# A change to a kernel

A Trainium2 kernel in raw Bass. Each change is traced through the code before it is run; then its result is given, and at the end why.

## The inputs

The reference program's inputs, by name, type and shape:

~~~text
x: float32 [32, 128, 256]
ctx_1024: float32 [32, 128, 256]
mask_BxS2_bf1: bool [32, 128]
L0_attn_w_ln1: float32 [256]
L0_attn_w_ln2: float32 [256]
L0_attn_W_qkvz: float32 [256, 3072]
L0_attn_W_ba: float32 [256, 16]
L0_attn_conv_w: float32 [2048, 4]
L0_attn_dt_bias: float32 [8]
L0_attn_A_log: float32 [8]
L0_attn_gate_norm_w: float32 [128]
L0_attn_W_out: float32 [1024, 256]
L0_attn_W_router: float32 [256, 8]
L0_attn_W_gate_e: float32 [8, 256, 128]
L0_attn_W_up_e: float32 [8, 256, 128]
L0_attn_W_down_e: float32 [8, 128, 256]
L0_xattn_Wq: float32 [256, 256]
L0_xattn_bq: float32 [256]
L0_xattn_Wk: float32 [256, 256]
L0_xattn_bk: float32 [256]
L0_xattn_Wv: float32 [256, 256]
L0_xattn_bv: float32 [256]
L0_xattn_Wo: float32 [256, 256]
L0_xattn_bo: float32 [256]
L0_ffn_col_emb: float32 [16, 256]
L0_ffn_gate_w1: float32 [256, 128]
L0_ffn_gate_b1: float32 [128]
L0_ffn_gate_w2: float32 [128, 16]
L0_ffn_gate_b2: float32 [16]
L0_ffn_W_cols: float32 [16, 256, 64]
L0_ffn_b_cols: float32 [16, 64]
L0_ffn_proj_w: float32 [1024, 256]
L0_ffn_proj_b: float32 [256]
L0_ffn_ln_g: float32 [256]
L0_ffn_ln_b: float32 [256]
~~~

## The kernel

This version passes the check below. Parts that the changes do not touch are left out, as marked.

~~~python
from contextlib import ExitStack
import numpy as np
import concourse.bass as bass
import concourse.mybir as mybir
F32 = mybir.dt.float32
BF16 = mybir.dt.bfloat16
U8 = mybir.dt.uint8
U32 = mybir.dt.uint32
ALU = mybir.AluOpType
ACT = mybir.ActivationFunctionType
AX_X = mybir.AxisListType.X
P = 128
D = 256
KC = D // P
HK, HV = 4, 8
DK = 128
QK_BLOCKS = 2 * HK
CONV_BLOCKS = QK_BLOCKS + HV
TAPS = 4
CONV_DIM = CONV_BLOCKS * P
NEXP = 8
NH, HD = 16, 16
NCOL = 16
# ... lines 24 to 28 left out
FILL = 1e8 * HD ** 0.5
# ... lines 30 to 36 left out
CONST_COLS = _at
# ... lines 38 to 57 left out
def spread():
    return ((np.arange(NCOL)[:, None] == np.arange(8 * P)[None, :] // 64) * 1.0).astype(np.float32)
class Signal:
    def __init__(self, ctx, nc, name, per=1):
        self.sem = ctx.enter_context(nc.semaphore(name))
        self.per = per
    def __call__(self, n, c=None):
        c = self.per if c is None else c
        return (self.sem, n * self.per if c == self.per else n * self.per - (self.per - c))
# ... lines 67 to 89 stand in the diff
          wc_d, bc_d, wp_d, bp_d, lng_d, lnb_d, out_d):
    B = x_d.shape[0]
    with ExitStack() as ctx:
        def sb(name, shape, dt=F32):
            return ctx.enter_context(nc.sbuf_tensor(name, shape, dt))
        def sig(name, per=1):
            return Signal(ctx, nc, name, per)
        const = sb("const", [P, CONST_COLS])
        wqkvz = sb("wqkvz", [P, KC, CONV_DIM + HV * P])
        wba = sb("wba", [P, KC, 2 * HV])
        convw = sb("convw", [P, CONV_BLOCKS, TAPS])
        ln12 = sb("ln12", [P, 2, KC])
        lnrow = sb("lnrow", [P, 2 * KC, P])
        dtb = sb("dtb", [P, HV])
        negA = sb("negA", [P, HV])
        gnw = sb("gnw", [P, 1])
        wout = sb("wout", [P, HV, D])
        wr = sb("wr", [P, KC, NEXP])
        wg = sb("wg", [P, KC, NEXP * P])
        wu = sb("wu", [P, KC, NEXP * P])
        wd = sb("wd", [P, NEXP, D])
        wq = sb("wq", [P, KC, 2 * P])
        wk = sb("wk", [P, KC, 2 * P])
        wv = sb("wv", [P, KC, D])
        wo = sb("wo", [P, 2, D])
        bq = sb("bq", [P, 2])
        bk = sb("bk", [P, 2])
        rows = sb("rows", [P, 5, D])
        BV, BO, BP, LG, LB = range(5)
        ce_stat = sb("ce_stat", [NCOL, 4])
        cenT = sb("cenT", [P, KC, NCOL])
        w1 = sb("w1", [P, KC, P])
        b1 = sb("b1", [P, 1])
        w2 = sb("w2", [P, NCOL])
        b2 = sb("b2", [P, NCOL])
        wc = sb("wc", [P, KC, NCOL * 64])
        bc = sb("bc", [P, 8])
        wp = sb("wp", [P, 8, D])
        ident_bf = sb("ident_bf", [P, P], BF16)
        below_bf = sb("below_bf", [P, 4 * P], BF16)
        spread_bf = sb("spread_bf", [P, 8 * P], BF16)
        ones = sb("ones", [P, 32])
        nhalf = sb("nhalf", [P, NCOL])
# ... lines 133 to 136 left out
        xin = sb("xin", [P, D])
        xres = sb("xres", [P, D])
        junk_a = sb("junk_a", [P, D])
# ... lines 140 to 172 left out
        core = u
# ... lines 174 to 183 left out
        junk_b = junk_a
# ... lines 185 to 212 left out
        spread_in = flat[0:NCOL, 0:8, :].rearrange("p a f -> p (a f)")
# ... lines 214 to 221 left out
        lg = sb("lg", [P, 8, NCOL])
        LBIAS, LTANH, LSIG, LOGIT, LTE, LNUM, LDEN, LEXP = range(8)
        lrec = sb("lrec", [P, NCOL])
# ... lines 225 to 228 left out
        wT = sb("wT", [P, P], BF16)
        y3p = sb("y3p", [P, D])
        y3 = sb("y3", [P, D])
        y3g = x2
        y4 = sb("y4", [P, D])
        yout = sb("yout", [P, D])
        ce, ce_junk, cen = yout[0:NCOL, :], junk_b[0:NCOL, :], y4[0:NCOL, :]
        A = [ctx.enter_context(nc.psum_tensor(f"bank_a{i}", [P, 512], F32)) for i in range(4)]
        Bk = [ctx.enter_context(nc.psum_tensor(f"bank_b{i}", [P, 512], F32)) for i in range(4)]
        DOWN = (1, 1, 2, 2, 3, 3, 0, 0)
        GROUPS = ((3, HK), (0, 0), (2, 2 * HK), (1, 3 * HK))
        A_LEVEL = (A[0], A[3])
        TOP, BOT = slice(0, 64), slice(64, P)
# ... lines 242 to 248 stand in the diff
        prep = sig("prep")
        filled = sig("filled")
        ce_sumsq, alog_exp, ce_rnorm, cen_ok = sig("ce_sumsq"), sig("alog_exp"), sig("ce_rnorm", 2), sig("cen_ok")
        ce_ps = sig("ce_ps")
        x_loaded, c_loaded, m_loaded = sig("x_loaded", 16), sig("c_loaded", 16), sig("m_loaded", 16)
        stored = sig("stored", 16)
        pe_passed, dve_passed, pool_passed = sig("pe_passed"), sig("dve_passed"), sig("pool_passed")
        x_sumsq, x_rstd, x_res, x_norm = sig("x_sumsq"), sig("x_rstd", 2), sig("x_res"), sig("x_norm")
# ... lines 257 to 285 left out
        sum_ps, pv_ps, rsum_ok, ao_ok, xo_ps = sig("sum_ps"), sig("pv_ps"), sig("rsum_ok"), sig("ao_ok"), sig("xo_ps")
        y2b_ok, rx_ok, y2T_ps, y2T_ok = sig("y2b_ok", 2), sig("rx_ok", 3), sig("y2T_ps"), sig("y2T_ok")
        hg_ps, hT_ok, c_ps, gc_ok, lg_ps = sig("hg_ps"), sig("hT_ok"), sig("c_ps", 2), sig("gc_ok", 2), sig("lg_ps")
# ... lines 289 to 296 stand in the diff
                   (rows[:, LB, :], lnb_d.partition_broadcast(P)), (b2[:, :], b2_d.partition_broadcast(P))]
        dense_wo = [(wo[32 * j + HD * c:32 * j + HD * c + HD, :, :], wo_d[32 * j:32 * j + HD, c:4:2, :])
# ... lines 299 to 310 stand in the diff
            return ap.unsqueeze(2).to_broadcast([ap.shape[0], ap.shape[1], n])
        block = ctx.enter_context(nc.Block())
        def run(steps, order, engine, before_b):
            plan = [(step.partition("@")[0], int(step.partition("@")[2] or dict(a=0, b=1, c=2)[step[0]])) for step in order]
            assert sorted(steps) == sorted(name for name, _ in plan)
# ... lines 316 to 323 left out
        def _(sp):
            def load_x(n):
                if not first(n):
                    sp.wait_ge(*x_norm(n - 1))
                    sp.wait_ge(*x_res(n - 1))
                sp.dma_start(xin[:, :], x_d[n - 1, :, :]).then_inc(x_loaded.sem, 16)
            def load_ctx(n):
                if not first(n):
                    sp.wait_ge(*cT_ps(n - 1))
                    sp.wait_ge(*madj_ok(n - 1))
                sp.dma_start(cin[:, :], ctx_d[n - 1, :, :]).then_inc(c_loaded.sem, 16)
                sp.dma_start(m_u8[:, :], mask_d[n - 1, :, :].broadcast_to([P, P])).then_inc(m_loaded.sem, 16)
            def store(n):
# ... lines 337 to 342 stand in the diff
                part = slice(512 * g, 512 * g + 512)
                sp.dma_start(wqkvz[:, :, part], wqkvz_d[:, :, part]).then_inc(wqkvz_in[g].sem, 16)
            for dst, src in loads_b:
                sp.dma_start(dst[:], src).then_inc(w_b.sem, 16)
            for dst, src in small_b + dense_wo + raw_qk:
                sp.dma_start(dst, src).then_inc(w_b.sem, 16)
            for dst, src in dense_b:
                sp.dma_start(dst, src, allow_slow_non_contiguous=True).then_inc(w_b.sem, 16)
# ... lines 351 to 362 left out
            sp.wait_ge(*stored(B))
        @block.tensor
        def _(pe):
            mm, tr = nc.tensor.matmul, nc.tensor.transpose
            def a_xT(n):
# ... lines 368 to 386 left out
            def zgate(n, half):
                if first(n):
                    pe.wait_ge(wqkvz_in[4 + half].sem, 16)
                pe.wait_ge(*tap_last(n, (8, 4)[half]))
                for c in range(KC):
                    o = CONV_DIM + 512 * half
                    last = mm(A[(0, 3)[half]][:, :], xnT[:, c, :], wqkvz[:, c, o:o + 512],
# ... lines 394 to 399 stand in the diff
                last.then_inc(ba_ps.sem, 1)
            def a_ss(n):
# ... lines 402 to 406 left out
            def a_st(n):
# ... lines 408 to 426 left out
            def a_kk(n):
# ... lines 428 to 433 left out
            def a_qk(n):
# ... lines 435 to 458 left out
            def a_pa(n):
# ... lines 460 to 464 left out
            def a_pb(n):
# ... lines 466 to 471 left out
            def a_mt(n):
# ... lines 473 to 510 left out
            def b_cT(n):
# ... lines 512 to 515 left out
            def b_v(n):
# ... lines 517 to 522 left out
            def b_x2T(n):
# ... lines 524 to 527 left out
            def b_router(n):
# ... lines 529 to 550 left out
            def b_k(n):
# ... lines 552 to 559 left out
            def b_y1T(n):
# ... lines 561 to 564 left out
            def b_q(n):
# ... lines 566 to 573 left out
            def c_s(n):
# ... lines 575 to 593 left out
            def c_R(n):
# ... lines 595 to 599 left out
            def c_pv(n):
# ... lines 601 to 608 left out
            def c_xo(n):
# ... lines 610 to 613 left out
            def c_y2T(n):
                pe.wait_ge(*c_yn(n, 1))
                for c in range(KC):
# ... lines 617 to 622 stand in the diff
                last.then_inc(hg_ps.sem, 1)
                for c in range(KC):
                    mm(Bk[1][:, 0:NCOL], y2T[:, c, :], cenT[:, c, :], start=(c == 0), stop=(c == KC - 1))
            def columns(n, half):
                for b in range(4):
                    o = (4 * half + b) * P
                    for c in range(KC):
                        last = mm(Bk[2 + half][:, b * P:(b + 1) * P], wc[:, c, o:o + P], y2T[:, c, :],
                                  start=(c == 0), stop=(c == KC - 1))
                last.then_inc(c_ps.sem, 1)
            def c_lg(n):
                pe.wait_ge(*hT_ok(n))
                mm(Bk[1][:, 32:32 + NCOL], hT[:, :], w2[:, :], start=True, stop=True).then_inc(lg_ps.sem, 1)
            def c_wT(n):
                pe.wait_ge(*lchain(n, 5))
                tr(Bk[0][:, 0:P], onehot[:, :], ident).then_inc(wT_ps.sem, 1)
            def c_spread(n):
                pe.wait_ge(*wT_ok(n))
                for half in range(2):
                    for b in range(4):
                        o = (4 * half + b) * P
                        last = mm(Bk[half][:, b * P:(b + 1) * P], spread_bf[:, o:o + P], wT[:, :], start=True, stop=True)
                    last.then_inc(wb_ps.sem, 1)
            def mix(n, half):
                pe.wait_ge(*gcw_ok(n, 1 + half))
                for b in range(4 * half, 4 * half + 4):
# ... lines 649 to 668 stand in the diff
                            ("b_dn", down), ("c_c", columns), ("c_pj", mix)):
                for half in range(2):
                    steps[f"{name}{half}"] = lambda n, f=f, half=half: f(n, half)
            for name, f in (("a_qkv", qkv), ("b_gu", gate_up), ("c_pT", prob_T)):
                for i in range(4):
                    steps[f"{name}{i}"] = lambda n, f=f, i=i: f(n, i)
            for name, count, f in (("a_la", 4, level_a), ("a_lb", 4, level_b)):
                for k in range(count):
                    for half in range(2):
                        steps[f"{name}{k}{half}"] = lambda n, f=f, k=k, half=half: f(n, k, half)
            run(steps, ORDER["pe"], pe, before_b)
        @block.scalar
        def _(act):
            fn = nc.scalar.activation
            def a_sum(n):
                act.wait_ge(*x_loaded(n))
                fn(junk_a[:, :], xin[:, :], ACT.Square, accum_out=st_a[:, 0:1]).then_inc(x_sumsq.sem, 1)
            def a_xT(n):
                act.wait_ge(*xnT_ps(n))
                fn(xnT[:, :, :], A[1][:, 0:D], ACT.Copy).then_inc(xnT_ok.sem, 1)
            def qkv(n, g):
                bank, block = GROUPS[g]
                act.wait_ge(*qkv_ps(n, g + 1))
                fn(ypad[:, block:block + 4, TAPS - 1:], quad(A[bank]), ACT.Copy).then_inc(y_ok.sem, 1)
# ... lines 693 to 696 left out
            def zgate(n, half):
# ... lines 698 to 700 left out
                fn(heads(zs, half), quad(A[(0, 3)[half]]), ACT.Silu).then_inc(zs_ok.sem, 1)
            def a_ba(n):
# ... lines 703 to 710 left out
            def a_sq(n):
# ... lines 712 to 715 left out
            def a_st(n):
                act.wait_ge(*ss_ps(n))
                fn(ssT, A[3][:, 0:2 * P].rearrange("p (e t) -> p e t", t=P), ACT.Copy).then_inc(ssT_ok.sem, 1)
            def a_ln(n):
                act.wait_ge(*gates(n, 4))
                fn(gate[:, EABS, :], gate[:, NABS, :], ACT.Exp).then_inc(eln.sem, 1)
                act.wait_ge(*eln(n, 1))
                fn(gate[:, LNP, :], gate[:, EABS, :], ACT.Ln, bias=ones[:, 0:1]).then_inc(eln.sem, 1)
            def exponents(n, half):
                act.wait_ge(*decay_ps(n, 1 + half))
                fn(heads(decay, half), quad(A[(0, 3)[half]]), ACT.Exp).then_inc(decay_ok.sem, 1)
            def a_zf(n):
# ... lines 728 to 731 left out
            def a_zo(n):
# ... lines 733 to 737 left out
            def a_mt(n):
                act.wait_ge(*carry_ps(n))
                fn(zfull[BOT, :, TOP], A[0][BOT, :].rearrange("p (h c) -> p h c", c=64), ACT.Copy, scale=-1.0).then_inc(carry_ok.sem, 1)
            def score_z(n, half):
                act.wait_ge(*sz_ps(n, 1 + half))
                fn(scoreT[TOP, 4 * half:4 * half + 4, :], quad(A[1 + half])[TOP, :, :], ACT.Copy).then_inc(sz_ok.sem, 1)
            def read(n, half):
                act.wait_ge(*o_ps(n, 1 + half))
                for h in range(4 * half, 4 * half + 4):
                    last = fn(junk_o[:, h, :], A[1 + half][:, (h % 4) * P:(h % 4 + 1) * P], ACT.Square,
# ... lines 748 to 753 stand in the diff
                act.wait_ge(*cT_ps(n))
                fn(cT[:, :, :], Bk[0][:, 0:D], ACT.Copy).then_inc(cT_ok.sem, 1)
            def b_sum(n):
                act.wait_ge(*h_ok(n))
                fn(junk_b[:, :], hmid[:, :], ACT.Square, accum_out=st_b[:, 0:1]).then_inc(h_sumsq.sem, 1)
            def b_x2T(n):
                act.wait_ge(*x2T_ps(n))
                fn(x2T[:, :, :], Bk[3][:, 0:D], ACT.Copy).then_inc(x2T_ok.sem, 1)
            def b_rl(n):
                act.wait_ge(*rl_ps(n))
                fn(rl[:, :], Bk[0][:, 0:NEXP], ACT.Copy).then_inc(rl_ok.sem, 1)
            def expert_silu(n, half):
                act.wait_ge(*gu_ps(n, 1 + 2 * half))
                fn(heads(sg, half), quad(Bk[(1, 3)[half]]), ACT.Silu).then_inc(sg_ok.sem, 1)
            def b_rt(n):
                act.wait_ge(*routing(n, 1))
                fn(rmix[:, 1:2], rmix[:, 0:1], ACT.Tanh, scale=0.5).then_inc(rtanh.sem, 1)
            def b_y1T(n):
                act.wait_ge(*y1T_ps(n))
                fn(y1T[:, :, :], Bk[0][:, 0:D], ACT.Copy).then_inc(y1T_ok.sem, 1)
            def b_q(n):
# ... lines 775 to 785 left out
            def prob_T(n, i):
                act.wait_ge(*probT_ps(n, 2 * i + 1))
                fn(probT[:, 2 * i, :, :], quad(Bk[2 * i]), ACT.Copy).then_inc(pTa_ok.sem, 1)
            def c_R(n):
                act.wait_ge(*sum_ps(n))
                fn(rsum, Bk[1][:, 0:D].rearrange("p (a b) -> p a b", b=P), ACT.Copy).then_inc(rsum_ok.sem, 1)
            def a_seg(n):
# ... lines 793 to 796 left out
            def c_y2T(n):
                act.wait_ge(*y2T_ps(n))
                fn(y2T[:, :, :], Bk[3][:, 0:D], ACT.Copy).then_inc(y2T_ok.sem, 1)
            def c_h(n):
                act.wait_ge(*hg_ps(n))
                fn(hT[:, :], Bk[0][:, 0:P], ACT.Gelu, bias=b1[:, 0:1]).then_inc(hT_ok.sem, 1)
            def columns(n, half):
                act.wait_ge(*c_ps(n, 1 + half))
                for b in range(4):
                    last = fn(gc[:, 4 * half + b, :], Bk[2 + half][:, b * P:(b + 1) * P], ACT.Gelu,
                              bias=bc[:, 4 * half + b:4 * half + b + 1])
                last.then_inc(gc_ok.sem, 1)
            def c_lt(n):
                act.wait_ge(*lb_ok(n))
                fn(lg[:, LTANH, :], lg[:, LBIAS, :], ACT.Tanh, scale=0.5).then_inc(ltanh.sem, 1)
            def c_te(n):
                act.wait_ge(*lchain(n, 6))
                fn(lg[:, LTE, :], lg[:, LOGIT, :], ACT.Tanh, scale=0.5, bias=lsm[:, 1:2]).then_inc(ltanh.sem, 1)
            def c_wT(n):
                act.wait_ge(*wT_ps(n))
# ... lines 817 to 828 stand in the diff
                            ("b_oT", core_T), ("b_sg", expert_silu), ("c_pT", prob_T),
                            ("c_c", columns)):
                for half in range(2):
                    steps[f"{name}{half}"] = lambda n, f=f, half=half: f(n, half)
            for name, f in (("a_qkv", qkv), ("a_mix", silu), ("c_exp", exps)):
                for i in range(4):
                    steps[f"{name}{i}"] = lambda n, f=f, i=i: f(n, i)
            run(steps, ORDER["act"], act, before_b)
        @block.vector
        def _(dve):
            tt, ts, stt = nc.vector.tensor_tensor, nc.vector.tensor_scalar, nc.vector.scalar_tensor_tensor
            def a_xn(n):
                dve.wait_ge(*x_rstd(n))
                dve.wait_ge(*x_loaded(n))
                stt(xn[:, :], xin[:, :], st_a[:, 2:3], lnrow[:, 0:KC, :].rearrange("p c q -> p (c q)"), ALU.mult, ALU.mult).then_inc(x_norm.sem, 1)
            def taps(n, g, k):
                if k == 0:
                    dve.wait_ge(*y_ok(n, g + 1))
                for b in range(4):
# ... lines 848 to 852 left out
                    stt(acc[:, c, :], ypad[:, c, k:k + P], convw[:, c, k:k + 1], acc[:, c, :],
                        ALU.mult, ALU.add).then_inc(conv.sem, 1)
            def a_ss(n):
                dve.wait_ge(*st_ps(n))
                ts(sse[:, :].rearrange("p (q e) -> p q e", e=2),
                   A[3][:, 2 * P:4 * P].rearrange("p (e q r) -> p q e r", q=4, r=32)[:, :, :, 0], EPS_RMS, None, ALU.add).then_inc(sse_ok.sem, 1)
# ... lines 859 to 869 left out
            def a_lower(n):
# ... lines 871 to 873 left out
            def a_score(n):
                dve.wait_ge(*qk_ps(n))
                times_decay(scoreT, A[2]).then_inc(score_ok.sem, 1)
            def a_init(n):
# ... lines 878 to 905 left out
            def a_pa(n):
# ... lines 907 to 909 left out
            def a_low(n):
# ... lines 911 to 918 left out
            def b_hid(n):
# ... lines 920 to 930 left out
            def b_v(n):
# ... lines 932 to 937 left out
            def b_x2(n):
                dve.wait_ge(*h_rstd(n))
                stt(x2[:, :], hmid[:, :], st_b[:, 2:3], lnrow[:, KC:2 * KC, :].rearrange("p c q -> p (c q)"), ALU.mult, ALU.mult).then_inc(x2_ok.sem, 1)
            def b_top(n):
# ... lines 942 to 964 left out
            def b_k(n):
# ... lines 966 to 971 left out
            def b_y1(n):
# ... lines 973 to 982 left out
            def c_rec(n):
# ... lines 984 to 989 left out
            def c_ao(n):
# ... lines 991 to 993 left out
            def c_sum2(n):
# ... lines 995 to 999 left out
            def c_y2(n):
                normalize(n, 1, y2, y2p).then_inc(c_yn.sem, 1)
            def c_lb(n):
                dve.wait_ge(*lg_ps(n))
                tt(lg[:, LBIAS, :], Bk[1][:, 32:32 + NCOL], b2[:, :], ALU.add).then_inc(lb_ok.sem, 1)
            def c_route(n):
# ... lines 1006 to 1018 left out
            def c_weight(n):
                dve.wait_ge(*ltanh(n, 2))
                ts(lg[:, LNUM, :], lg[:, LTE, :], 1.0, None, ALU.add).then_inc(lchain.sem, 1)
                ts(lg[:, LDEN, :], lg[:, LTE, :], -1.0, 1.0, ALU.mult, ALU.add).then_inc(lchain.sem, 1)
# ... lines 1023 to 1030 left out
            def gated(n, half):
                dve.wait_ge(*wb_ps(n, 1 + half))
                dve.wait_ge(*gc_ok(n, 1 + half))
                tt(heads(gcw, half), heads(gc, half), quad(Bk[half]), ALU.mult).then_inc(gcw_ok.sem, 1)
            def c_sum3(n):
# ... lines 1036 to 1038 left out
                stt(y3p[:, :], Bk[2][:, 0:D], lsm[:, 3:4], y2pb[:, :], ALU.mult, ALU.add).then_inc(c_ysum.sem, 1)
                dve.wait_ge(*c_ysum(n, 2))
                stats(n, 2, y3p)
            def c_y3(n):
                normalize(n, 2, y3, y3p).then_inc(c_yn.sem, 1)
                dve.wait_ge(*c_yn(n, 2))
                tt(y3g[:, :], y3[:, :], rows[:, LG, :], ALU.mult).then_inc(y3_ok.sem, 1)
                dve.wait_ge(*y3_ok(n, 1))
                tt(y4[:, :], y3g[:, :], y2lb[:, :], ALU.add).then_inc(y3_ok.sem, 1)
                dve.wait_ge(*y3_ok(n, 2))
                stats(n, 3, y4)
            def c_y4(n):
# ... lines 1051 to 1078 stand in the diff
            for name, f in (("a_u", values), ("a_core", core_), ("b_act", routed), ("b_ys", weighted), ("c_pT", prob_T),
                            ("c_gc", gated)):
                for half in range(2):
                    steps[f"{name}{half}"] = lambda n, f=f, half=half: f(n, half)
            for name, f in (("c_max", smaxes),):
                for i in range(4):
                    steps[f"{name}{i}"] = lambda n, f=f, i=i: f(n, i)
# ... lines 1086 to 1094 left out
        def _(pool):
            tt, ts = nc.gpsimd.tensor_tensor, nc.gpsimd.tensor_scalar
            def power(out, base):
                return tt(out, base, nhalf[:, 0:base.shape[-1]], ALU.pow)
            def a_x(n):
                pool.wait_ge(*x_loaded(n))
                pool.wait_ge(*x_sumsq(n)).then_inc(pool_passed.sem, 1)
                ts(st_a[:, 1:2], st_a[:, 0:1], 1.0 / D, EPS_RMS, ALU.mult, ALU.add).then_inc(x_rstd.sem, 1)
                pool.wait_ge(*x_rstd(n, 1))
                power(st_a[:, 2:3], st_a[:, 1:2]).then_inc(x_rstd.sem, 1)
# ... lines 1105 to 1111 stand in the diff
                pool.wait_ge(*gates(n, 1)).then_inc(pool_passed.sem, 1)
                ts(gate[:, SPM, :], gate[:, ADT, :], 0.0, 0.0, ALU.max, ALU.add).then_inc(gates.sem, 1)
                ts(gate[:, MINA, :], gate[:, ADT, :], 0.0, 0.0, ALU.min, ALU.add).then_inc(gates.sem, 1)
                pool.wait_ge(*gates(n, 3))
                tt(gate[:, NABS, :], gate[:, MINA, :], gate[:, SPM, :], ALU.subtract).then_inc(gates.sem, 1)
                pool.wait_ge(*tb_ok(n)).then_inc(pool_passed.sem, 1)
                ts(gate[:, BETA, :], gate[:, TB, :], 0.5, 0.5, ALU.mult, ALU.add).then_inc(gates.sem, 1)
            def pairs(ap):
                return ap.rearrange("p (a b) -> p a b", b=HV // HK)
            def a_sc(n):
# ... lines 1122 to 1126 left out
                tt(pairs(krb[:, :]), pairs(gate[:, BETA, :]), rk, ALU.mult).then_inc(kscale.sem, 1)
                pool.wait_ge(*kscale(n, 1))
                tt(pairs(ckk[:, :]), pairs(krb[:, :]), rk, ALU.mult).then_inc(kscale.sem, 1)
                tt(pairs(irk[:, :]), cols(sse[:, HK:2 * HK], HV // HK), rk, ALU.mult).then_inc(kscale.sem, 1)
                pool.wait_ge(*kscale(n, 2)).then_inc(pool_passed.sem, 1)
                scale = cols(ckk[:, :], BLK)
                tt(eyec[:, :, :], con("eye_blocks").unsqueeze(1).to_broadcast([P, HV, BLK]), scale, ALU.mult)\
                    .then_inc(kscale.sem, 1)
                tt(pairc[:, :, :], con("level1").unsqueeze(1).to_broadcast([P, HV, BLK]), scale, ALU.mult)\
                    .then_inc(kscale.sem, 1)
            def a_g(n):
# ... lines 1138 to 1143 stand in the diff
                    last = ts(gseg[:, h, :], con("upto"), gate[:, G, h:h + 1], None, ALU.mult)
                last.then_inc(gseg_ok.sem, 1)
            def a_rq(n):
                ts(ostat[:, RQS, 0:HK], rqk[:, 0:HK], DK ** -0.5, 0.0, ALU.mult, ALU.add).then_inc(o_scale.sem, 1)
                pool.wait_ge(*o_scale(n, 1))
                rq = cols(ostat[:, RQS, 0:HK], HV // HK)
                tt(pairs(ostat[:, RQ2, :]), rq, rq, ALU.mult).then_inc(o_scale.sem, 1)
            def out_scale(n, half):
                h, done = slice(4 * half, 4 * half + 4), 2 + 4 * half
                pool.wait_ge(*o_scale(n, done))
                pool.wait_ge(*o_sumsq(n, 1 + half))
                tt(ostat[:, OM, h], ostat[:, OSS, h], ostat[:, RQ2, h], ALU.mult).then_inc(o_scale.sem, 1)
                pool.wait_ge(*o_scale(n, done + 1)).then_inc(pool_passed.sem, 1)
                ts(ostat[:, OV, h], ostat[:, OM, h], 1.0 / P, EPS_RMS, ALU.mult, ALU.add).then_inc(o_scale.sem, 1)
                pool.wait_ge(*o_scale(n, done + 2))
                power(ostat[:, OP, h], ostat[:, OV, h]).then_inc(o_scale.sem, 1)
                pool.wait_ge(*o_scale(n, done + 3))
                tt(pairs(ostat[:, OSC, h]), pairs(ostat[:, OP, h]), cols(ostat[:, RQS, 2 * half:2 * half + 2], 2),
                   ALU.mult).then_inc(o_scale.sem, 1)
            def b_xh(n):
                pool.wait_ge(*h_ok(n))
                tt(xh[:, :], hmid[:, :], xres[:, :], ALU.add).then_inc(xh_ok.sem, 1)
            def b_mask(n):
# ... lines 1167 to 1169 left out
                for c in range(2):
                    ts(madj[:, c, :], m_u8[:, :], con("parity")[:, c:c + 1], None, ALU.mult).then_inc(madj_ok.sem, 1)
                ts(fill_bf[:, :], m_u8[:, :], FILL, -FILL, ALU.mult, ALU.add).then_inc(madj_ok.sem, 1)
            def b_rs(n):
                pool.wait_ge(*h_sumsq(n)).then_inc(pool_passed.sem, 1)
                ts(st_b[:, 1:2], st_b[:, 0:1], 1.0 / D, EPS_RMS, ALU.mult, ALU.add).then_inc(h_rstd.sem, 1)
                pool.wait_ge(*h_rstd(n, 1))
                power(st_b[:, 2:3], st_b[:, 1:2]).then_inc(h_rstd.sem, 1)
            def b_rd(n):
                pool.wait_ge(*top_ok(n))
                tt(rmix[:, 0:1], top8[:, 0:1], top8[:, 1:2], ALU.subtract).then_inc(routing.sem, 1)
            def b_rt(n):
# ... lines 1182 to 1189 left out
                tt(route[:, :], r12[:, 0, :], r12[:, 1, :], ALU.add).then_inc(routing.sem, 1)
            def rstd(n, k):
                stat, done, base = (c_bn, c_rstd, 2 * k - 2) if k else (ln_bn, ln_rstd, 0)
                pool.wait_ge(*stat(n, base + 2)).then_inc(pool_passed.sem, 1)
                ts(lnv[:, k, 0:1], mv[:, k, 1:2], 1.0, EPS_LN, ALU.mult, ALU.add).then_inc(done.sem, 1)
                pool.wait_ge(*done(n, base + 1))
                power(lnv[:, k, 1:2], lnv[:, k, 0:1]).then_inc(done.sem, 1)
            def b_y1b(n):
                pool.wait_ge(*yn(n))
                tt(y1b[:, :], y1[:, :], rows[:, BO, :], ALU.add).then_inc(y1b_ok.sem, 1)
            def c_rx(n):
                pool.wait_ge(*c_rstd(n, 2)).then_inc(pool_passed.sem, 1)
                ts(rx[:, 0:1], mv[:, 1, 1:2], lnv[:, 1, 1:2], lnv[:, 1, 1:2], ALU.mult, ALU.mult).then_inc(rx_ok.sem, 1)
                pool.wait_ge(*rx_ok(n, 1)).then_inc(pool_passed.sem, 1)
                ts(rx[:, 1:2], rx[:, 0:1], float(D), 1e-24, ALU.mult, ALU.max).then_inc(rx_ok.sem, 1)
                pool.wait_ge(*rx_ok(n, 2))
                power(rx[:, 2:3], rx[:, 1:2]).then_inc(rx_ok.sem, 1)
            def c_y2b(n):
                pool.wait_ge(*c_yn(n, 1))
                for out, row in ((y2pb, BP), (y2lb, LB)):
                    tt(out[:, :], y2[:, :], rows[:, row, :], ALU.add).then_inc(y2b_ok.sem, 1)
            def c_sig(n):
                pool.wait_ge(*ltanh(n, 1)).then_inc(pool_passed.sem, 1)
                ts(lg[:, LSIG, :], lg[:, LTANH, :], 0.5, 0.5, ALU.mult, ALU.add).then_inc(lsig.sem, 1)
            nc.gpsimd.memset(nhalf[:, :], -0.5).then_inc(filled.sem, 1)
            nc.gpsimd.memset(ones[:, :], 1.0).then_inc(filled.sem, 1)
            nc.gpsimd.memset(ypad[:, :, 0:TAPS - 1], 0.0).then_inc(filled.sem, 1)
            nc.gpsimd.memset(zfull[:, :, :], 0.0).then_inc(filled.sem, 1)
            nc.gpsimd.memset(vpad[:, :, :], 0.0).then_inc(filled.sem, 1)
# ... lines 1219 to 1239 stand in the diff
                steps[name] = lambda n, k=k: rstd(n, k)
            run(steps, ORDER["pool"], pool, before_b)
def kernel(**inputs):
    import concourse.bacc as bacc
    from concourse.bass_utils import run_bass_kernel_spmd
    a = {k.split("_", 2)[2] if k.startswith("L0") else k: np.asarray(v) for k, v in inputs.items()}
# ... lines 1246 to 1261 left out
    arrays = dict(
        x=a["x"], ctx=a["ctx_1024"], mask=a["mask_BxS2_bf1"].astype(np.uint8)[:, None, :], const=constants(), spread=spread(),
        wqkvz=rows_first(a["W_qkvz"]), wba=rows_first(a["W_ba"]),
        convw=a["conv_w"].reshape(CONV_BLOCKS, P, TAPS).transpose(1, 0, 2),
        ln12=np.stack([a["w_ln1"].reshape(KC, P).T, a["w_ln2"].reshape(KC, P).T], 1),
        dt=a["dt_bias"], alog=a["A_log"], gnw=a["gate_norm_w"][:, None], wout=rows_first(a["W_out"]),
        wr=rows_first(a["W_router"]), wg=experts(a["W_gate_e"]), wu=experts(a["W_up_e"]),
        wd=a["W_down_e"].transpose(1, 0, 2),
        wq=head_rows(a["Wq"]), wk=head_rows(a["Wk"]), wv=rows_first(a["Wv"].T), wo=rows_first(padded_heads(a["Wo"].T)),
        bq=head_bias(a["bq"], 1.0), bk=head_bias(a["bk"], FILL), bv=a["bv"], bo=a["bo"],
        ce=a["col_emb"], w1=rows_first(a["gate_w1"]), b1=a["gate_b1"][:, None], w2=a["gate_w2"], b2=a["gate_b2"],
        wc=experts(a["W_cols"]), bc=a["b_cols"].reshape(8, P).T, wp=rows_first(a["proj_w"]), bp=a["proj_b"],
# ... lines 1274 to 1284 left out
~~~

## The check

Each version is built for the chip and then run in the instruction-level simulator with its race detector on. The run must end, and the outputs must be finite and agree with the reference within bounds. A version can fail by a data race, a semaphore race, a deadlock, NaN or inf, wrong values, a read of memory that it has not written, or a refusal by the build. The simulator fills memory that was never written with NaN and refuses most reads of bytes that still belong to an earlier tile.

## Change 1, to the kernel above

~~~diff
--- before.py
+++ after.py
@@ -67,23 +67,23 @@
 def first(n):
     return isinstance(n, int) and n == 1
 ORDER = dict(
-    pe="a_lb10@1 b_gu0@2 b_gu1@2 a_lb11@1 a_la20@1 b_gu2@2 b_gu3@2 b_dn0@2 a_lb20@1 a_la21@1 a_xT b_dn1@2 "
-       "a_qk@1 a_lb21@1 a_la30@1 b_k@2 a_ba a_la31@1 a_lb30@1 a_lb31@1 b_y1T@2 a_pa@1 b_q@2 a_pb@1 c_s "
-       "a_mt@1 a_vT1@1 a_qkv0 a_sz0@1 a_sz1@1 c_pT0 a_o0@1 c_pT1 a_qkv1 c_pT2 a_o1@1 c_pT3 a_z1 c_R c_pv "
-       "a_z0 c_xo a_qkv2 a_qkv3 c_y2T a_ss c_h a_st c_c0 c_lg c_c1 a_dec0 c_wT a_kk c_spread a_dec1 c_pj0 "
-       "b_oT0 b_oT1 c_pj1 b_w0 b_w1 a_la00 a_la01 b_cT a_lb00 a_lb01 a_vT0 b_v b_x2T a_la10 a_la11 b_router".split(),
-    act="b_sum@2 b_cT@2 b_x2T@2 b_rl@2 a_sum b_rt@2 b_sg0@2 a_mix3@1 b_sg1@2 a_xT b_y1T@2 a_zf@1 b_q@2 a_ba "
-       "a_zo@1 c_exp0 a_mt@1 c_exp1 c_exp2 a_sz0@1 a_qkv0 c_exp3 a_sz1@1 a_o0@1 a_qkv1 a_o1@1 c_pT1 c_pT0 "
-       "c_R a_ln a_mix0 a_z1 a_mix1 a_z0 a_sq a_qkv2 c_y2T a_st c_h a_qkv3 c_lt a_seg c_c0 c_te c_wT c_c1 "
+    pe="a_lb10@1 b_gu0@2 b_gu1@2 a_lb11@1 a_la20@1 b_gu2@2 b_gu3@2 b_dn0@2 a_lb20@1 a_la21@1 a_xT b_dn1@2 a_qk@1 "
+       "a_lb21@1 a_la30@1 b_k@2 a_ba a_la31@1 a_lb30@1 a_lb31@1 b_y1T@2 w_cen@1 a_pa@1 b_q@2 a_pb@1 c_s a_mt@1 "
+       "a_vT1@1 a_qkv0 a_sz0@1 a_sz1@1 c_pT0 a_o0@1 c_pT1 a_qkv1 c_pT2 a_o1@1 c_pT3 a_z1 c_R c_pv a_z0 c_xo "
+       "a_qkv2 a_qkv3 c_y2T a_ss c_h a_st c_c0 c_lg c_c1 a_dec0 c_wT a_kk c_spread a_dec1 c_pj0 b_oT0 b_oT1 c_pj1 "
+       "b_w0 b_w1 a_la00 a_la01 b_cT a_lb00 a_lb01 a_vT0 b_v b_x2T a_la10 a_la11 b_router".split(),
+    act="w_cen@1 b_sum@2 b_cT@2 b_x2T@2 b_rl@2 a_sum w_gate@0 b_rt@2 b_sg0@2 a_mix3@1 b_sg1@2 a_xT b_y1T@2 a_zf@1 "
+       "b_q@2 a_ba a_zo@1 c_exp0 a_mt@1 c_exp1 c_exp2 a_sz0@1 a_qkv0 c_exp3 a_sz1@1 a_o0@1 a_qkv1 a_o1@1 c_pT1 "
+       "c_pT0 c_R a_ln a_mix0 a_z1 a_mix1 a_z0 a_sq a_qkv2 c_y2T a_st c_h a_qkv3 c_lt a_seg c_c0 c_te c_wT c_c1 "
        "a_dec0 a_dec1 b_oT0 b_oT1 a_mix2".split(),
-    dve="a_lb10@1 a_u0@1 a_conv32@1 b_act0@2 a_lb11@1 a_la20@1 b_act1@2 a_xn b_ys0@2 a_la21@1 a_lb20@1 "
-       "b_ys1@2 a_lb21@1 a_la30@1 a_la31@1 b_y1@2 a_lb30@1 a_lb31@1 b_k@2 a_pa@1 a_score@1 c_max0 c_max1 "
-       "a_low@1 c_max2 a_u1@1 c_max3 a_conv00 a_conv01 c_pT0 a_conv02 c_rec a_conv10 c_pT1 a_conv11 "
-       "a_core0@1 c_ao a_core1@1 a_conv12 c_sum2 c_y2 a_conv20 a_ss a_conv21 c_lb a_conv22 c_route c_y4@3 "
-       "a_conv30 c_gc0 c_weight c_gc1 a_lower a_init c_sum3 b_hid a_la00 a_la01 c_y3 b_x2 a_lb00 a_lb01 "
-       "a_la10 a_conv31 b_v a_la11 b_top".split(),
-    pool="b_rd@2 a_xr@1 a_x b_rt@2 b_ln0@2 b_mask@2 a_ga b_y1b@2 a_osc0@1 a_osc1@1 c_ln1 a_g c_rx c_sig c_y2b "
-       "a_sc c_ln2 b_rs c_ln3 a_rq b_xh".split(),
+    dve="w_spread@1 a_lb10@1 a_u0@1 a_conv32@1 b_act0@2 a_lb11@1 a_la20@1 b_act1@2 a_xn w_gate@0 b_ys0@2 a_la21@1 "
+       "a_lb20@1 b_ys1@2 a_lb21@1 a_la30@1 a_la31@1 b_y1@2 a_lb30@1 a_lb31@1 b_k@2 w_cen@1 a_pa@1 a_score@1 "
+       "c_max0 c_max1 a_low@1 c_max2 w_cenT@1 a_u1@1 c_max3 a_conv00 a_conv01 c_pT0 a_conv02 c_rec a_conv10 c_pT1 "
+       "a_conv11 a_core0@1 w_out@1 c_ao a_core1@1 a_conv12 c_sum2 c_y2 a_conv20 a_ss a_conv21 c_lb a_conv22 "
+       "c_route c_y4@3 a_conv30 c_gc0 c_weight c_gc1 a_lower a_init c_sum3 b_hid a_la00 a_la01 c_y3 b_x2 a_lb00 "
+       "a_lb01 a_la10 a_conv31 b_v a_la11 b_top".split(),
+    pool="b_rd@2 a_xr@1 w_cen@1 a_x w_res@0 b_rt@2 b_ln0@2 b_mask@2 a_ga b_y1b@2 a_osc0@1 a_osc1@1 c_ln1 a_g c_rx "
+       "c_sig c_y2b a_sc c_ln2 b_rs c_ln3 a_rq w_pack@1 b_xh".split(),
 )
 def build(nc, x_d, ctx_d, mask_d, const_d, spread_d, wqkvz_d, wba_d, convw_d, ln12_d, dt_d, alog_d, gnw_d, wout_d,
           wr_d, wg_d, wu_d, wd_d, wq_d, wk_d, wv_d, wo_d, bq_d, bk_d, bv_d, bo_d, ce_d, w1_d, b1_d, w2_d, b2_d,
@@ -242,7 +242,7 @@
         PAIRS = ((slice(0, BLK), slice(BLK, 2 * BLK)), (slice(2 * BLK, 3 * BLK), slice(3 * BLK, P)))
         def quad(bank):
             return bank[:, :].rearrange("p (a b) -> p a b", b=P)
-        w_a, w_b = sig("weights_a"), sig("weights_b")
+        w_0, w_a, w_b = sig("weights_0"), sig("weights_a"), sig("weights_b")
         packed = sig("packed", 8)
         wqkvz_in = [sig(f"wqkvz_in{g}") for g in range(6)]
         wout_ok = sig("wout_ok")
@@ -289,8 +289,9 @@
         lb_ok, ltanh, lsig, lchain = sig("lb_ok"), sig("ltanh", 2), sig("lsig"), sig("lchain", 11)
         wT_ps, wT_ok, wb_ps, gcw_ok, pj_ps = sig("wT_ps"), sig("wT_ok"), sig("wb_ps", 2), sig("gcw_ok", 2), sig("pj_ps")
         y3_ok, y_out = sig("y3_ok", 2), sig("y_out")
-        loads_a = [(const[:, :], const_d), (ce, ce_d), (spread_in, spread_d), (wba[:, :, :], wba_d), (convw[:, :, :], convw_d), (ln12[:, :, :], ln12_d)]
-        loads_b = [(wout, wout_d), (gnw, gnw_d), (wr, wr_d), (wg, wg_d), (wu, wu_d), (wd, wd_d), (wv, wv_d), (w1, w1_d), (w2, w2_d), (wc, wc_d), (bc, bc_d), (wp, wp_d), (b1, b1_d)]
+        loads_0 = [(const[:, :], const_d), (ln12[:, :, :], ln12_d)]
+        loads_a = [(wba[:, :, :], wba_d), (convw[:, :, :], convw_d)]
+        loads_b = [(ce, ce_d), (spread_in, spread_d), (wout, wout_d), (gnw, gnw_d), (wr, wr_d), (wg, wg_d), (wu, wu_d), (wd, wd_d), (wv, wv_d), (w1, w1_d), (w2, w2_d), (wc, wc_d), (bc, bc_d), (wp, wp_d), (b1, b1_d)]
         small_a = [(dtb[:, :], dt_d.partition_broadcast(P)), (negA[:, :], alog_d.partition_broadcast(P))]
         small_b = [(rows[:, BV, :], bv_d.partition_broadcast(P)), (rows[:, BO, :], bo_d.partition_broadcast(P)),
                    (rows[:, BP, :], bp_d.partition_broadcast(P)), (rows[:, LG, :], lng_d.partition_broadcast(P)),
@@ -299,12 +300,13 @@
                     for j in range(4) for c in range(2)]
         raw = probT[:, :, :, :].rearrange("p a b f -> p (a b f)").rearrange("p (w k f) -> p w k f", w=2, k=KC)
         raw_qk = [(raw[:, i, :, :], w_d) for i, w_d in enumerate((wq_d, wk_d))]
-        dense_b = [(b[32 * j + HD * c:32 * j + HD * c + HD, o:o + 1], b_d[32 * j:32 * j + HD, 2 * o + c:2 * o + c + 1])
-                   for b, b_d in ((bq, bq_d), (bk, bk_d)) for j in range(4) for o in range(2) for c in range(2)]
+        dense_b = [(b[32 * j + HD * c:32 * j + HD * c + HD, :], b_d[32 * j:32 * j + HD, c:4:2])
+                   for b, b_d in ((bq, bq_d), (bk, bk_d)) for j in range(4) for c in range(2)]
+        W_0 = 16 * len(loads_0)
         W_A = 16 * (len(loads_a) + len(small_a))
         W_B = 16 * (len(loads_b) + len(small_b) + len(dense_wo) + len(raw_qk) + len(dense_b))
         FILLS = 7
-        PREP = 8
+        CASTS, PREP = 3, 8
         def heads(t, half):
             return t[:, 4 * half:4 * half + 4, :]
         def cols(ap, n):
@@ -337,6 +339,8 @@
                 sp.wait_ge(*y_out(n))
                 sp.dma_start(out_d[n - 1, :, :], yout[:, :]).then_inc(stored.sem, 16)
             load_x(1)
+            for dst, src in loads_0:
+                sp.dma_start(dst, src).then_inc(w_0.sem, 16)
             for dst, src in loads_a + small_a:
                 sp.dma_start(dst, src).then_inc(w_a.sem, 16)
             for g in (1, 0, 2, 3, 4, 5):
@@ -394,6 +398,8 @@
                               start=(c == 0), stop=(c == KC - 1))
                 last.then_inc(z_ps.sem, 1)
             def a_ba(n):
+                if first(n):
+                    pe.wait_ge(w_a.sem, W_A)
                 pe.wait_ge(*xnT_ok(n))
                 for c in range(KC):
                     last = mm(A[1][:, D:D + 2 * HV], xnT[:, c, :], wba[:, c, :], start=(c == 0), stop=(c == KC - 1))
@@ -617,6 +623,8 @@
                     last = tr(Bk[3][:, c * P:(c + 1) * P], y2[:, c * P:(c + 1) * P], ident)
                 last.then_inc(y2T_ps.sem, 1)
             def c_h(n):
+                if first(n):
+                    pe.wait_ge(prep.sem, PREP)
                 pe.wait_ge(*y2T_ok(n))
                 for c in range(KC):
                     last = mm(Bk[0][:, 0:P], w1[:, c, :], y2T[:, c, :], start=(c == 0), stop=(c == KC - 1))
@@ -649,20 +657,22 @@
                     last = mm(Bk[2][:, 0:D], gcw[:, b, :], wp[:, b, :], start=(b == 0), stop=(b == 7))
                 if half == 1:
                     last.then_inc(pj_ps.sem, 1)
-            pe.wait_ge(w_a.sem, W_A)
+            pe.wait_ge(w_0.sem, W_0)
             pe.wait_ge(filled.sem, FILLS)
             pe.wait_ge(cen_ok.sem, 1)
             for i in range(2 * KC):
                 last = mm(Bk[2][:, i * P:(i + 1) * P], ln_wide[:, i, :], ident, start=True, stop=True)
             last.then_inc(ce_ps.sem, 1)
-            pe.wait_ge(cen_ok.sem, 2)
-            for c in range(KC):
-                last = tr(Bk[1][:, c * P:c * P + NCOL], cen[:, c * P:(c + 1) * P], const[0:NCOL, 0:NCOL])
-            last.then_inc(ce_ps.sem, 1)
-            pe.wait_ge(prep.sem, PREP)
+            pe.wait_ge(prep.sem, CASTS + 1)
+            def w_cen(n):
+                if first(n):
+                    pe.wait_ge(cen_ok.sem, 2)
+                    for c in range(KC):
+                        last = tr(Bk[1][:, c * P:c * P + NCOL], cen[:, c * P:(c + 1) * P], const[0:NCOL, 0:NCOL])
+                    last.then_inc(ce_ps.sem, 1)
             def before_b():
                 pe.wait_ge(w_b.sem, W_B)
-            steps = dict(a_xT=a_xT, a_ba=a_ba, a_ss=a_ss, a_st=a_st, a_kk=a_kk, a_qk=a_qk, a_pa=a_pa, a_pb=a_pb, a_mt=a_mt, b_cT=b_cT, b_v=b_v, b_x2T=b_x2T,
+            steps = dict(w_cen=w_cen, a_xT=a_xT, a_ba=a_ba, a_ss=a_ss, a_st=a_st, a_kk=a_kk, a_qk=a_qk, a_pa=a_pa, a_pb=a_pb, a_mt=a_mt, b_cT=b_cT, b_v=b_v, b_x2T=b_x2T,
                          b_router=b_router, b_k=b_k, b_y1T=b_y1T, b_q=b_q, c_s=c_s, c_R=c_R, c_pv=c_pv, c_xo=c_xo, c_y2T=c_y2T, c_h=c_h,
                          c_lg=c_lg, c_wT=c_wT, c_spread=c_spread)
             for name, f in (("a_z", zgate), ("a_vT", values), ("a_dec", exponents), ("a_sz", score_z), ("a_o", read), ("b_oT", core_T), ("b_w", project),
@@ -748,6 +758,8 @@
                               accum_out=ostat[:, OSS, h:h + 1])
                 last.then_inc(o_sumsq.sem, 1)
             def core_T(n, half):
+                if first(n):
+                    act.wait_ge(prep.sem, CASTS + 3)
                 act.wait_ge(*coreT_ps(n, 1 + half))
                 fn(heads(coreT, half), quad(Bk[half]), ACT.Copy).then_inc(coreT_ok.sem, 1)
             def b_cT(n):
@@ -817,12 +829,16 @@
                 fn(wT[:, :], Bk[0][:, 0:P], ACT.Copy).then_inc(wT_ok.sem, 1)
             def before_b():
                 act.wait_ge(w_b.sem, W_B)
-            act.wait_ge(w_a.sem, W_A)
-            fn(ce_junk[:, :], ce[:, :], ACT.Square, accum_out=ce_stat[:, 0:1]).then_inc(ce_sumsq.sem, 1)
-            fn(negA[:, :], negA[:, :], ACT.Exp).then_inc(alog_exp.sem, 1)
+            def w_gate(n):
+                if first(n):
+                    act.wait_ge(w_0.sem, W_0)
+                    act.wait_ge(w_a.sem, W_A)
+                    fn(negA[:, :], negA[:, :], ACT.Exp).then_inc(alog_exp.sem, 1)
+            def w_cen(n):
+                if first(n):
+                    fn(ce_junk[:, :], ce[:, :], ACT.Square, accum_out=ce_stat[:, 0:1]).then_inc(ce_sumsq.sem, 1)
             act.wait_ge(filled.sem, FILLS)
-            act.wait_ge(prep.sem, PREP)
-            steps = dict(a_sum=a_sum, a_xT=a_xT, a_ba=a_ba, a_sq=a_sq, a_st=a_st, a_ln=a_ln, a_zf=a_zf, a_zo=a_zo, a_mt=a_mt, a_seg=a_seg, c_R=c_R, b_cT=b_cT,
+            steps = dict(w_gate=w_gate, w_cen=w_cen, a_sum=a_sum, a_xT=a_xT, a_ba=a_ba, a_sq=a_sq, a_st=a_st, a_ln=a_ln, a_zf=a_zf, a_zo=a_zo, a_mt=a_mt, a_seg=a_seg, c_R=c_R, b_cT=b_cT,
                          b_sum=b_sum, b_x2T=b_x2T, b_rl=b_rl, b_rt=b_rt, b_y1T=b_y1T, b_q=b_q, c_y2T=c_y2T, c_h=c_h,
                          c_lt=c_lt, c_te=c_te, c_wT=c_wT)
             for name, f in (("a_z", zgate), ("a_dec", exponents), ("a_sz", score_z), ("a_o", read),
@@ -1051,28 +1067,38 @@
                 if not first(n):
                     dve.wait_ge(*stored(n - 1))
                 normalize(n, 3, yout, y4).then_inc(y_out.sem, 1)
-            dve.wait_ge(w_a.sem, W_A)
+            dve.wait_ge(w_0.sem, W_0)
             dve.wait_ge(filled.sem, FILLS)
             ts(ln_wide, ln12[:, :, :].rearrange("p i c -> p (i c)").unsqueeze(2).to_broadcast([P, 2 * KC, P]), 1.0, None,
                ALU.add).then_inc(cen_ok.sem, 1)
             nc.vector.tensor_copy(ident_bf[:, :], ident).then_inc(prep.sem, 1)
             nc.vector.tensor_copy(row0_bf[:, :], con("row0").to_broadcast([P, P])).then_inc(prep.sem, 1)
             nc.vector.tensor_copy(quad(below_bf), con("below").unsqueeze(1).to_broadcast([P, 4, P])).then_inc(prep.sem, 1)
-            nc.vector.tensor_copy(spread_bf[0:NCOL, :], spread_in).then_inc(prep.sem, 1)
             dve.wait_ge(ce_ps.sem, 1)
             nc.vector.tensor_copy(lnrow[:, :, :], quad(Bk[2])).then_inc(prep.sem, 1)
-            dve.wait_ge(alog_exp.sem, 1)
-            ts(negA[:, :], negA[:, :], -1.0, None, ALU.mult).then_inc(prep.sem, 1)
-            dve.wait_ge(ce_rnorm.sem, 2)
-            ts(cen[:, :], ce[:, :], ce_stat[:, 2:3], None, ALU.mult).then_inc(cen_ok.sem, 1)
-            dve.wait_ge(ce_ps.sem, 2)
-            for c in range(KC):
-                nc.vector.tensor_copy(cenT[:, c, :], Bk[1][:, c * P:c * P + NCOL]).then_inc(prep.sem, 1)
-            dve.wait_ge(prep.sem, PREP)
+            dve.wait_ge(prep.sem, CASTS + 1)
+            def w_gate(n):
+                if first(n):
+                    dve.wait_ge(alog_exp.sem, 1)
+                    ts(negA[:, :], negA[:, :], -1.0, None, ALU.mult).then_inc(prep.sem, 1)
+            def w_spread(n):
+                if first(n):
+                    nc.vector.tensor_copy(spread_bf[0:NCOL, :], spread_in).then_inc(prep.sem, 1)
+            def w_cen(n):
+                if first(n):
+                    dve.wait_ge(ce_rnorm.sem, 2)
+                    ts(cen[:, :], ce[:, :], ce_stat[:, 2:3], None, ALU.mult).then_inc(cen_ok.sem, 1)
+            def w_cenT(n):
+                if first(n):
+                    dve.wait_ge(ce_ps.sem, 2)
+                    for c in range(KC):
+                        nc.vector.tensor_copy(cenT[:, c, :], Bk[1][:, c * P:c * P + NCOL]).then_inc(prep.sem, 1)
+            def w_out(n):
+                if first(n):
+                    ts(wout[:, :, :], wout[:, :, :], gnw[:, 0:1], None, ALU.mult).then_inc(wout_ok.sem, 1)
             def before_b():
                 dve.wait_ge(w_b.sem, W_B)
-                ts(wout[:, :, :], wout[:, :, :], gnw[:, 0:1], None, ALU.mult).then_inc(wout_ok.sem, 1)
-            steps = dict(a_xn=a_xn, a_ss=a_ss, a_lower=a_lower, a_score=a_score, a_init=a_init, a_pa=a_pa, a_low=a_low, b_hid=b_hid, c_rec=c_rec, b_v=b_v,
+            steps = dict(w_gate=w_gate, w_spread=w_spread, w_cen=w_cen, w_cenT=w_cenT, w_out=w_out, a_xn=a_xn, a_ss=a_ss, a_lower=a_lower, a_score=a_score, a_init=a_init, a_pa=a_pa, a_low=a_low, b_hid=b_hid, c_rec=c_rec, b_v=b_v,
                          b_x2=b_x2, b_top=b_top, b_k=b_k, b_y1=b_y1, c_ao=c_ao, c_sum2=c_sum2,
                          c_y2=c_y2, c_lb=c_lb, c_route=c_route, c_weight=c_weight, c_sum3=c_sum3, c_y3=c_y3,
                          c_y4=c_y4)
@@ -1105,7 +1131,8 @@
             def a_xr(n):
                 if not first(n):
                     pool.wait_ge(*xh_ok(n - 1)).then_inc(pool_passed.sem, 1)
-                ts(xres[:, :], xin[:, :], 1.0, 0.0, ALU.mult, ALU.add).then_inc(x_res.sem, 1)
+                if not first(n):
+                    ts(xres[:, :], xin[:, :], 1.0, 0.0, ALU.mult, ALU.add).then_inc(x_res.sem, 1)
             def a_ga(n):
                 pool.wait_ge(*ba_ok(n))
                 tt(gate[:, ADT, :], ba[:, HV:2 * HV], dtb[:, :], ALU.add).then_inc(gates.sem, 1)
@@ -1138,6 +1165,8 @@
                 pool.wait_ge(*eln(n))
                 tt(gate[:, SP, :], gate[:, SPM, :], gate[:, LNP, :], ALU.add).then_inc(gates.sem, 1)
                 pool.wait_ge(*gates(n, 6))
+                if first(n):
+                    pool.wait_ge(prep.sem, CASTS + 2)
                 tt(gate[:, G, :], gate[:, SP, :], negA[:, :], ALU.mult).then_inc(gates.sem, 1)
                 pool.wait_ge(*gates(n, 7)).then_inc(pool_passed.sem, 1)
                 for h in range(4):
@@ -1219,21 +1248,28 @@
             nc.gpsimd.memset(spread_bf[:, :], 0.0).then_inc(filled.sem, 1)
             nc.gpsimd.memset(onehot[:, :], 0.0).then_inc(filled.sem, 1)
             pool.wait_ge(filled.sem, FILLS)
-            pool.wait_ge(w_a.sem, W_A)
-            pool.wait_ge(ce_sumsq.sem, 1)
-            ts(ce_stat[:, 1:2], ce_stat[:, 0:1], 1.0, 1e-24, ALU.mult, ALU.max).then_inc(ce_rnorm.sem, 1)
-            pool.wait_ge(ce_rnorm.sem, 1)
-            tt(ce_stat[:, 2:3], ce_stat[:, 1:2], nhalf[0:NCOL, 0:1], ALU.pow).then_inc(ce_rnorm.sem, 1)
-            pool.wait_ge(prep.sem, PREP)
+            def w_res(n):
+                if first(n):
+                    ts(xres[:, :], xin[:, :], 1.0, 0.0, ALU.mult, ALU.add).then_inc(x_res.sem, 1)
+                    pool.wait_ge(w_0.sem, W_0)
+                    pool.wait_ge(w_a.sem, W_A)
+            def w_cen(n):
+                if first(n):
+                    pool.wait_ge(ce_sumsq.sem, 1)
+                    ts(ce_stat[:, 1:2], ce_stat[:, 0:1], 1.0, 1e-24, ALU.mult, ALU.max).then_inc(ce_rnorm.sem, 1)
+                    pool.wait_ge(ce_rnorm.sem, 1)
+                    tt(ce_stat[:, 2:3], ce_stat[:, 1:2], nhalf[0:NCOL, 0:1], ALU.pow).then_inc(ce_rnorm.sem, 1)
+            def w_pack(n):
+                if first(n):
+                    for i, w in enumerate((wq, wk)):
+                        for o in range(2):
+                            for c in range(2):
+                                dense = w[:, :, P * o:P * o + P].rearrange("p k (j c d) -> p k j c d", j=4, c=2)[:, :, :, c, :]
+                                padded = raw[:, i, :, P * (2 * o + c):P * (2 * o + c) + P].rearrange("p k (j t) -> p k j t", j=4)[:, :, :, 0:HD]
+                                ts(dense, padded, 1.0, 0.0, ALU.mult, ALU.add).then_inc(packed.sem, 1)
             def before_b():
                 pool.wait_ge(w_b.sem, W_B)
-                for i, w in enumerate((wq, wk)):
-                    for o in range(2):
-                        for c in range(2):
-                            dense = w[:, :, P * o:P * o + P].rearrange("p k (j c d) -> p k j c d", j=4, c=2)[:, :, :, c, :]
-                            padded = raw[:, i, :, P * (2 * o + c):P * (2 * o + c) + P].rearrange("p k (j t) -> p k j t", j=4)[:, :, :, 0:HD]
-                            ts(dense, padded, 1.0, 0.0, ALU.mult, ALU.add).then_inc(packed.sem, 1)
-            steps = dict(a_x=a_x, a_ga=a_ga, a_sc=a_sc, a_g=a_g, a_rq=a_rq, a_osc0=lambda n: out_scale(n, 0),
+            steps = dict(w_res=w_res, w_cen=w_cen, w_pack=w_pack, a_x=a_x, a_ga=a_ga, a_sc=a_sc, a_g=a_g, a_rq=a_rq, a_osc0=lambda n: out_scale(n, 0),
                          a_osc1=lambda n: out_scale(n, 1), a_xr=a_xr, b_xh=b_xh, b_mask=b_mask, b_rs=b_rs, b_rd=b_rd,
                          b_rt=b_rt, b_y1b=b_y1b, c_rx=c_rx, c_y2b=c_y2b, c_sig=c_sig)
             for k, name in enumerate(("b_ln0", "c_ln1", "c_ln2", "c_ln3")):
~~~

### Trace

1. Hunks in order.
- ORDER: adds steps `w_cen`, `w_gate`, `w_spread`, `w_cenT`, `w_out`, `w_res`, `w_pack`, with stage 0 or 1.
- New semaphore `w_0`. `loads_0` holds `const` and `ln12`; `ce` and `spread_in` move to `loads_b`.
- `dense_b`: 32 single-column DMAs become 16 two-column DMAs. New constants `W_0`, `CASTS`.
- SP issues `loads_0` after `load_x(1)`.
- PE: `a_ba` waits `w_a`, `c_h` waits `prep` 8, the prologue waits `w_0` and `prep` 4, and the `cen` transposes into `Bk[1]` become `w_cen`.
- ACT: `core_T` waits `prep` 6; the Exp and the Square become `w_gate` and `w_cen`; the prologue loses its `w_a` and `prep` waits.
- : the prologue waits `w_0` in place of `w_a`; five blocks become steps; the `wout` scale leaves `before_b`.
- Pool: the first `xres` copy moves to `w_res`, `a_g` waits `prep` 5, the `ce_stat` chain and the `wq`/`wk` packing become steps.

2. Round model. The body of `run` is left out. The plan gives each step a stage, and the names index a sample `n`. Read as a pipeline, round 0 runs the stage-0 steps for n=1, round 1 the stage-1 steps for n=1 and the stage-0 steps for n=2. Where `before_b` is called is not printed. The steps `w_cen@1` on ACT and `w_spread@1` and `w_out@1` on DVE hold no wait on `w_b`, so their reads of `ce`, `spread_in`, `wout` and `gnw` depend on it. Already in the old order `b_w0` at stage 1 needs `wout_ok`, which `before_b` raised, so the call comes no later than round 1. That fits a call at the start of that round.

3. DMA counts. `W_0` = 16·2 = 32. `W_A` = 16·(2+2) = 64. `W_B` = 16·(15+6+8+2+16) = 752; before, it was 16·(13+6+8+2+32) = 976. Each constant is computed from the lists that SP walks, and every printed wait asks for the full total. `dst[:]` is now applied to the access patterns `ce` and `spread_in`; the old code wrote `ce[:, :]` on the same object. For `dense_b`, `c:4:2` gives source columns c and c+2, which equal `2*o + c` for o = 0, 1, and the shapes are [16, 2] on both sides. The DMA keeps `allow_slow_non_contiguous=True`.

4. Is `prep` counted in a fixed order? All increments come from DVE: three casts (1 to 3), `lnrow` (4), `w_gate` in round 0 (5), `w_spread` at the head of round 1 (6), `w_cenT` twice (7, 8). That totals `PREP` = 8. The Trainium skill, PSUM — Partial Sum Buffer, gives the VectorE queue as strict FIFO. So `CASTS + 1` = 4 means `lnrow`, 5 means `negA` negated (the wait in Pool's `a_g`), 6 means `spread_bf` copied, and 8 means `cenT` done (the wait in `c_h`). `cen_ok` and `ce_ps` each keep one producer engine.

5. Does round 0 deadlock? ACT runs `a_sum`, then `w_gate`, which waits on DMA only. DVE runs `a_xn`, which needs `x_rstd` from Pool's `a_x`, which needs `x_sumsq` from `a_sum`. DVE's `w_gate` then needs `alog_exp`. Pool's `a_g` waits `prep` 5, raised by then. The chain has no cycle.

6. Does round 1 deadlock? ACT `w_cen` comes first and raises `ce_sumsq`; Pool `w_cen` raises `ce_rnorm` to 2; DVE `w_cen` sits after `a_lb31` and before `a_pa`; PE `w_cen` sits after `a_lb31` and before `a_pa`. DVE's `a_lb31` needs PE's `a_lb31`, which precedes PE's wait on `cen_ok` 2. DVE's `w_cenT` follows `a_pa`, `a_score` and `a_low`, which need PE steps that wait for DVE and ACT work, none of it behind `w_cenT`. Each wait is met in order.

7. Readers of the `w_a` group. `wba`: PE `a_ba` waits. `dtb`: Pool `a_ga` follows `w_res`, which waits `w_a`. `negA`: ACT `w_gate` waits. `convw` is read by DVE `taps`, and DVE lost `dve.wait_ge(w_a.sem, W_A)`. DVE's `w_gate` waits `alog_exp`, raised by an Exp issued after ACT's wait on `w_a`, and it precedes `a_conv00`. The order holds through ACT.

8. `xres` for n=1. `w_res` reads `xin` after `a_x` waited `x_loaded(1)`. `load_x(2)` waits `x_res(1)`, which `w_res` raises; `a_xr(1)` now emits nothing, so the count stays one per sample. For n=2, `a_xr@1` runs as before in round 2 behind `xh_ok(1)`.

9. Aliased buffers. `ce` is `yout[0:16]` and `cen` is `y4[0:16]`; both are next written by DVE in `c_y3` and `c_y4`, rounds later, behind long chains. `spread_in` aliases `flat`, whose definition is left out. The new `prep` 6 wait in ACT's `core_T` orders the `coreT` write after the copy; any other user of `flat` in round 0 is not visible. `raw` aliases `probT`, first written in `c_pT` at stage 2; `w_pack` runs in round 1, and the waits on `packed` lie in lines left out.

10. `Bk[1]`. PE `w_cen` writes it in round 1, and `w_cenT` reads it under `ce_ps` 2. The next PE users of the B banks in round 1 are `b_oT0`/`b_oT1`; ACT reads `Bk[half]`, so `b_oT1` writes `Bk[1]`. Its wait is left out; its input `core` comes from DVE `a_core1@1`, which stands after `w_cenT` in the DVE list, so the order goes through the DVE queue.

11. ACT's neighbours of `w_cen`. It writes `ce_junk = junk_b[0:NCOL, :]`, and `junk_b = junk_a`. Other ACT writers are `a_sum` (`junk_a[:, :]`) and `b_sum` (`junk_b[:, :]`). In the old code, `act.wait_ge(prep.sem, PREP)` stood between the Square of `ce` and `a_sum(1)`; `prep` 8 follows `ce_sumsq` through Pool, DVE and PE. That wait is removed.
- Before: `a_sum(1)` ran in round 0, and ACT later waited on `xnT_ps(1)`, which follows `x_sumsq(1)`. Ordered.
- After: round 1 on ACT reads `w_cen(1)`, four stage-2 steps with no sample yet, then `a_sum(2)`. Its only wait is `x_loaded(2)`. That load waits `x_norm(1)` and `x_res(1)`, and steps 5 and 8 show both are raised in round 0. Nothing on that path passes through `ce_sumsq`.
So two consecutive ACT instructions write partitions 0 to 15, 256 columns of `junk_a`, with no semaphore between them, whenever B ≥ 2.

12. Does queue order cover it? The page VectorE: DVE Perf Modes of the Trainium skill warns that a same-engine read after write is unsafe without a semaphore; about a same-engine write after write on ScalarE the Trainium skill does not say. The kernel avoids such pairs: `read` writes a separate slice `junk_o[:, h, :]` per instruction, and in the old order `b_sum(n)` is followed by waits on `x2T_ps(n)`, downstream of `h_sumsq(n)`, before `a_sum` rewrites the buffer. The new pair is the first printed one without such a chain. The bytes are junk, so values are unaffected; only the race detector sees it.

13. Weighing. Counts, shapes and wait chains close. The unordered write after write on `junk_a` between `w_cen(1)` and `a_sum(2)` is present on every schedule, early in round 1, ahead of any trouble with `Bk[1]`. The unseen aliasing of `flat` is only possible and would be of the same kind. The forecast is a data race, with real doubt over whether same-engine writes are reported.

Verdict before the run: it fails with a data race (chance of passing: 40 in 100).

### Result

The version failed with a data race.

~~~text
RaceCondition: Single-core race (core 0)
WRITE(junk_a) without proper synchronization with prior op WRITE(junk_a) which is Activation instruction #41, but this WRITE is only synchronized with Activation instructions through #37.
Prior Instruction I-21343 : ACT Activation wait:S[weights_b]>=752 out=[dt.float32@junk_a_set:[[256, 16], [1, 256]], dt.float32@ce_stat_set:[[4, 16], [1, 1]]] in=[dt.float32@yout_set:[[256, 16], [1, 256]], 0, 1, 0] func=ActivationFunctionType.Square  update:S[ce_sumsq]++1
Current Instruction I-21345 : ACT Activation wait:S[x_loaded]>=32 out=[dt.float32@junk_a_set:[[256, 128], [1, 256]], dt.float32@st_a_set:[[4, 128], [1, 1]]] in=[dt.float32@xin_set:[[256, 128], [1, 256]], 0, 1, 0] func=ActivationFunctionType.Square  update:S[x_sumsq]++1
~~~

## Why change 1 failed

Another version passed the same check. Against the failing version:

~~~diff
--- before.py
+++ after.py
@@ -232,7 +232,7 @@
         y3g = x2
         y4 = sb("y4", [P, D])
         yout = sb("yout", [P, D])
-        ce, ce_junk, cen = yout[0:NCOL, :], junk_b[0:NCOL, :], y4[0:NCOL, :]
+        ce, cen = yout[0:NCOL, :], y4[0:NCOL, :]
         A = [ctx.enter_context(nc.psum_tensor(f"bank_a{i}", [P, 512], F32)) for i in range(4)]
         Bk = [ctx.enter_context(nc.psum_tensor(f"bank_b{i}", [P, 512], F32)) for i in range(4)]
         DOWN = (1, 1, 2, 2, 3, 3, 0, 0)
@@ -836,7 +836,7 @@
                     fn(negA[:, :], negA[:, :], ACT.Exp).then_inc(alog_exp.sem, 1)
             def w_cen(n):
                 if first(n):
-                    fn(ce_junk[:, :], ce[:, :], ACT.Square, accum_out=ce_stat[:, 0:1]).then_inc(ce_sumsq.sem, 1)
+                    fn(cen[:, :], ce[:, :], ACT.Square, accum_out=ce_stat[:, 0:1]).then_inc(ce_sumsq.sem, 1)
             act.wait_ge(filled.sem, FILLS)
             steps = dict(w_gate=w_gate, w_cen=w_cen, a_sum=a_sum, a_xT=a_xT, a_ba=a_ba, a_sq=a_sq, a_st=a_st, a_ln=a_ln, a_zf=a_zf, a_zo=a_zo, a_mt=a_mt, a_seg=a_seg, c_R=c_R, b_cT=b_cT,
                          b_sum=b_sum, b_x2T=b_x2T, b_rl=b_rl, b_rt=b_rt, b_y1T=b_y1T, b_q=b_q, c_y2T=c_y2T, c_h=c_h,
~~~

Both instructions in the message are ACT Squares that dump their elementwise output into `junk_a`. I-21343 is `w_cen`: `fn(ce_junk[:, :], ce[:, :], ACT.Square, ...)`, with `ce_junk = junk_b[0:NCOL, :]` and `junk_b = junk_a`. I-21345 is `a_sum` for n=2 (`x_loaded` >= 32 = 2·16). They overlap on partitions 0 to 15, all 256 columns.

In the kernel before the change, `act.wait_ge(prep.sem, PREP)` stood between the `ce` Square and `a_sum`, and `prep` 8 follows `ce_sumsq`. The change removed that wait and put `w_cen@1` at the head of round 1. There `a_sum(2)` waits only on `x_loaded`, which depends on `x_norm(1)` and `x_res(1)`, both raised in round 0.

The deciding rule comes from the message: ACT queue order does not count as synchronization, even between two writes of one engine.

The passing version drops `ce_junk` and sends the Square's output to `cen[:, :]`. This removes the overlap and is a real cure. The next printed writer of `cen`, DVE `w_cen`, waits `ce_rnorm` 2, which follows `ce_sumsq` through Pool.

No printed line reads `junk_a`, and the accumulators go to separate tensors (`ce_stat`, `st_a`), so likely only the checker objects; not run on a chip.

The trace in hindsight. Step 11 decided it, naming the exact pair and the removed `prep` wait. 

The result settles step 12's doubt: two ScalarE writes to the same bytes with neither a wait nor a drain between them are reported. It also supports step 2, which inferred the left-out body of `run`: I-21343 carries `weights_b` >= 752, matching the step 3 count (47·16) and placing `before_b` just ahead of `w_cen`.

Steps 9 and 10 rested on left-out lines: the `flat` aliasing, the `packed` waits and the wait of `b_oT1`. The passing version leaves them unchanged, so the simulator reported no race there.

To carry over. When a prologue instruction moves into the pipelined steps, or a prologue wait is removed, follow the aliases of its throwaway output and check the next writer of those bytes on the same engine. Between two ACT writes this race detector wants a semaphore chain or an explicit drain even when the bytes are junk.
